# A change to a kernel

A Trainium2 kernel in raw Bass. Each change is traced through the code before it is run; then its result is given, and at the end why.

## The inputs

From the reference program:

~~~python
kernel_name = 'mk_audio_tower_d1_tok_audfeat768_r4_da238d'
~~~

The reference program's inputs, by name, type and shape:

~~~text
x: float32 [64, 256, 192]
L0_tok_W_w: float32 [192, 192]
L0_tok_W_b: float32 [192]
L0_tok_b: float32 [192]
L0_tok_V_w: float32 [1, 192]
L0_tok_V_b: float32 [1]
L0_tok_P_w: float32 [192, 192]
L0_tok_P_b: float32 [192]
L0_attn_basis_w: float32 [64, 192]
L0_attn_core: float32 [64, 64]
L0_attn_head_residual: float32 [12, 64, 64]
L0_attn_value_w: float32 [192, 192]
L0_attn_value_b: float32 [192]
L0_ffn_gate_weight: float32 [8, 192]
L0_ffn_gate_bias: float32 [8]
L0_ffn_w1: float32 [8, 128, 192]
L0_ffn_w2: float32 [8, 192, 128]
L0_ffn_w3: float32 [8, 128, 192]
L0_ffn_sw1: float32 [128, 192]
L0_ffn_sw2: float32 [192, 128]
L0_ffn_sw3: float32 [128, 192]
~~~

## The kernel

This version passes the check below. Parts that the changes do not touch are left out, as marked.

~~~python
import numpy as np
import concourse.bass as bass
from concourse import mybir
from contextlib import ExitStack
F32 = mybir.dt.float32
F16 = mybir.dt.float16
I32 = mybir.dt.int32
ALU = mybir.AluOpType
ACT = mybir.ActivationFunctionType
AX = mybir.AxisListType
B, S, D = 64, 256, 192
PL, STRIDE = 4, 2
P = (S - PL) // STRIDE + 1
NH, R = 12, 64
HD = D // NH
HV = HD + 1
U = 4
NU = NH // U
UW = U * P
NP = NH // 2
QW = NP * P
E, TOPK, G = 8, 2, 4
I = 128
NE = E + 1
CUT = D + 1 - 128
SHIFT = 2.0 ** 15
TB = 4
NG = B // TB
LAST = B + 14
# ... lines 30 to 36 stand in the diff
FFN_MAX, FFN_ROW, FFN_TOP, FFN_ALL, FFN_SCALES = 14, 17, 17, 20, 20
EARLY = (E, 0)
HI_SPLITS = {21 + m: (("w2", "w3", "w1")[m // 2], EARLY[m % 2]) for m in range(6)}
LO_SPLITS = {23: ("w2", E, 0), 24: ("w2", 0, 0)}
LO_SPLITS.update({25 + m: (("w3", "w1")[m // 4], EARLY[m // 2 % 2], m % 2) for m in range(8)})
OVERWRITES = {18: (2, 2), 27: (4, 6), 45: (6, 10)}
HI_TILES = {4: "w3", 6: "w1", 8: "w2"}
LO_TILES = {7: ("w3", 0), 8: ("w3", 1), 9: ("w1", 0), 10: ("w1", 1), 11: ("w2", 0)}
def tile_of(n):
    return (n, E) if n < NG else ((n - NG) % NG, (n - NG) // NG)
def next_expert(n):
    e = (n - NG) // NG + 1
    return e if n >= NG and e < E else None
def his(e):
    return 6 + 3 * e
def los(e):
    return 10 + 5 * e
# ... lines 54 to 58 left out
    for it in range(LAST):
# ... lines 60 to 62 left out
def audio_tower(nc, x, x_t, w_tok, b_tok, v_tok, vb_tok, p_tok, attn_w, attn_vb, core, head_res,
                gate_w, gate_b, w1, w3, w2, eye, out):
    with ExitStack() as ctx:
# ... lines 66 to 77 left out
        eye_s = sb("eye_s", [128, 128])
        eye16 = sb("eye16", [128, 128], F16)
        AW = 128 + D
        attn_hi = sb("attn_hi", [128, 3, AW], F16)
        attn_lo = sb("attn_lo", [128, 2, AW], F16)
# ... lines 83 to 89 left out
        head_hi = sb("head_hi", [128, NP, 128], F16)
        head_lo = sb("head_lo", [128, NP, 128], F16)
        stage = sb("stage", [128, 64 * 53])
        gate_raw = sb("gate_raw", [128, 3, E])
        head_raw = stage[:, 0:NH * R].rearrange("p (h s) -> p h s", h=NH)
# ... lines 95 to 97 left out
        NSC = 7
        BASIS, VALUE, GATE, HEADS, W1, W3, W2 = range(NSC)
        amax = sb("amax", [128, NSC])
# ... lines 101 to 105 left out
        amax_diag = sb("amax_diag", [4, 4])
        ones_row = sb("ones_row", [4, 128])
        power = sb("power", [128, NSC])
        inverse = sb("inverse", [128, NSC])
# ... lines 110 to 123 left out
        pooled = sb("pooled", [P, 2, D + 1])
# ... lines 125 to 145 left out
        attn_raw = q_a[:].rearrange("p a n -> p (a n)").bitcast(F32)[:, 0:3 * AW].rearrange("p (a n) -> p a n", a=3)
# ... lines 147 to 169 left out
        inner_lo = over_b[:, 4 * GW:6 * GW].rearrange("p (a n) -> p a n", a=2)
        zd = q_pair[:].rearrange("p a n -> p (a n)").rearrange("p (r n) -> p r n", r=3)
        HALF = GW // 2
        sizes = (("sig", E), ("biased", E), ("masked", E), ("rank", E), ("cmp", E),
                 ("group", G), ("group_rank", G), ("group_cmp", G), ("norm", 1))
        room, at = {}, 0
        for name, width in sizes:
            room[name] = stage[0:P, at:at + B * width].rearrange("p (b e) -> p b e", e=width)
            at += B * width
        sig, biased, masked, rank, comp = (room[n] for n in ("sig", "biased", "masked", "rank", "cmp"))
        group, group_rank, group_cmp, norm = (room[n] for n in ("group", "group_rank", "group_cmp", "norm"))
        tok_bank, pool_bank, lat_bank, turn_bank = (bank(n) for n in ("tok_b", "pool_b", "lat_b_", "turn_b"))
        q_bank, max_bank, s_bank, ctx_bank = (bank(n) for n in ("q_bank", "max_b", "s_bank", "ctx_b"))
        banks = [tok_bank, pool_bank, lat_bank, s_bank, q_bank, max_bank, ctx_bank, turn_bank]
        att_ps = turn_bank[0:P, 0:NU * 128].rearrange("p (h d) -> p h d", d=32)
        lat16 = lat_bank[:, :].bitcast(F16)
# ... lines 186 to 192 stand in the diff
            "tok_psum", "pooledT_psum", "h_psum", "z1T_psum", "lat_psum",
            "val_psum", "q_psum", "max_psum", "s_psum", "ctx_psum", "maxT_psum", "att_psum",
            "z2T_psum", "logit_psum",
            "tanh_done", "win_exp", "pooledT_copied", "h_copied", "xn1", "z1T_copied", "lat_hi", "q_hi",
            "exp_done", "maxT_copied", "ctxT_copied", "xn2", "z2_hi", "z2T_copied",
            "score_done", "win_max_done", "win_z_done", "win_r_done", "stats1", "mv1", "lat_lo", "val_done",
            "q_lo", "max_done", "max_hi", "max_hl_done", "recip_done", "att_done", "res_done", "stats2", "mv2",
            "logits_copied",
            "prod_done", "half_done", "pooled_done", "vpe_done", "rstd_done", "shift1", "shift2",
            "z1_hi", "z1_done", "z2_done", "lat_copied",
            "gate_tanh", "gate_step", "ranks_started", "h1_psum", "h3_psum", "silu_done", "inner_done",
            "inner_hi_done", "inner_lo_done", "y_psum", "acc_done", "last_acc", "stored",
        )}
        block = ctx.enter_context(nc.Block())
        @block.sync
        def _(sp):
# ... lines 209 to 246 left out
            for dst, src in ((v_tok_s[:], v_tok), (vb_s[:], vb_tok), (eye_s[:], eye)):
                sp.dma_start(dst, src).then_inc(s["tok_params"], 16)
            load_frames(0)
            sp.dma_start(head_raw, head_res).then_inc(s["head_params"], 16)
            sp.dma_start(core_raw, core).then_inc(s["head_params"], 16)
            load_tokens(1)
            for dst, src in ((attn_raw, attn_w), (gate_raw[:], gate_w)):
# ... lines 254 to 258 left out
            def step(it):
# ... lines 260 to 270 left out
                if it == FFN_ROW:
                    sp.wait_ge(s["ffn_amax"], 10)
                    sp.dma_start(amax_row[:].rearrange("o (p c) -> o p c", c=3), amax[:, W1:NSC]
                                 ).then_inc(s["ffn_rows"], 16)
                if it == FFN_ALL:
                    sp.wait_ge(s["ffn_top"], 1)
                    sp.dma_start(amax_all[:, W1:NSC], amax_top_ffn[:].unsqueeze(1).to_broadcast([1, 128, 3])
                                 ).then_inc(s["ffn_all"], 16)
# ... lines 279 to 301 left out
            def store(first, count):
                for rows in (slice(0, 112), slice(112, P)):
# ... lines 304 to 325 left out
        def _(pool):
            for m, (place, value) in enumerate((
# ... lines 328 to 331 left out
                pool.memset(place, value).then_inc(s["consts"], 1)
                pool.wait_ge(s["consts"], m + 1)
            def weigh(n):
                if on(n):
                    pool.wait_ge(s["win_exp"], n + 1)
                    pool.wait_ge(s[f"wins_in{n % 2}"], 16 * (n // 2 + 1))
                    pool.tensor_tensor(wins[0:P, n % 2, :, :], wins[0:P, n % 2, :, :],
                                       win_e[:, n % 2, :].unsqueeze(2).to_broadcast([P, PL, D]),
                                       ALU.mult).then_inc(s["prod_done"], 1)
# ... lines 341 to 373 left out
            def first_shift(n):
                if on(n):
                    pool.wait_ge(s["rstd_done"], n + 1)
                    pool.tensor_scalar(shift[:, n % 2, 0:1], mv[:, n % 2, 0, 0:1], rstd[:, n % 2, 0:1], -1.0,
                                       ALU.mult, ALU.mult).then_inc(s["shift1"], 1)
            def second_shift(n):
                if LAG <= n < B + LAG:
                    pool.wait_ge(s["rstd_done"], n + 1)
                    pool.tensor_scalar(shift[:, n % 2, 1:2], mv[:, n % 2, 1, 0:1], rstd[:, n % 2, 1:2], -1.0,
                                       ALU.mult, ALU.mult).then_inc(s["shift2"], 1)
# ... lines 384 to 389 left out
            def first_lo(n):
                if on(n):
                    pool.wait_ge(s["z1_hi"], n + 1)
                    pool.tensor_tensor(z1[:, n % 2, D:2 * D], xn1[:, n % 2, :], z1[:, n % 2, 0:D],
                                       ALU.subtract).then_inc(s["z1_done"], 1)
# ... lines 395 to 398 left out
            def second_lo(n):
                if on(n):
                    pool.wait_ge(s["xn2"], n + 1)
                    pool.wait_ge(s["z2_hi"], n + 1)
                    pool.tensor_tensor(z2[:, n % 2, D:2 * D], xn2[:, n % 2, :], z2[:, n % 2, 0:D],
                                       ALU.subtract).then_inc(s["z2_done"], 1)
            def inner_los(n, half_):
                for m in range(2):
# ... lines 407 to 409 left out
                    part = slice(m * HALF, (m + 1) * HALF)
                    pool.tensor_tensor(inner_lo[:, half_, part], inner[:, half_, part], inner_hi[:, half_, part],
                                       ALU.subtract).then_inc(s["inner_lo_done"], 1)
            def step(it):
# ... lines 414 to 424 left out
                if it in HI_SPLITS:
                    name, e = HI_SPLITS[it]
                    pool.wait_ge(s["ffn_scaled"], 1)
                    if name == "w2":
                        pool.tensor_scalar(w2_hi[:, e, :], w2_raw[:, e, :], inverse[:, W2:W2 + 1], None,
                                           ALU.mult).then_inc(s["ffn_hi"], 1)
                    else:
                        c, raw, hi, lo = ffn[name]
                        cols = slice(e * I, (e + 1) * I)
                        pool.tensor_scalar(hi[:, :, cols], raw[:, :, cols], inverse[:, c:c + 1], None,
                                           ALU.mult).then_inc(s["ffn_hi"], 1)
# ... lines 436 to 447 left out
        def _(act):
# ... lines 449 to 460 left out
            def copy_pooledT(n):
                if on(n):
# ... lines 463 to 465 left out
                    act.activation(pooledT[:, n % 2, :], pool_bank[:, 0:2 * P],
                                   ACT.Copy).then_inc(s["pooledT_copied"], 1)
            def copy_h(n):
                if on(n):
                    act.wait_ge(s["h_psum"], n + 1)
                    act.wait_ge(s["win_r_done"], n + 1)
                    act.activation(res[:, n, :], pool_bank[0:P, 0:D], ACT.Copy,
                                   scale=win_r[:, n % 2, :]).then_inc(s["h_copied"], 1)
            def first_norm(n):
                if on(n):
# ... lines 476 to 478 left out
                    act.activation(xn1[:, n % 2, :], res[:, n, :], ACT.Identity, bias=shift[:, n % 2, 0:1],
                                   scale=rstd[:, n % 2, 0:1]).then_inc(s["xn1"], 1)
            def copy_z1T(n):
                if on(n):
# ... lines 483 to 486 left out
                    act.activation(z1T[:, n % 2, :, :], lat16[:, 0:384].rearrange("p (c n) -> p c n", c=3)[:, :, 0:P],
                                   ACT.Copy).then_inc(s["z1T_copied"], 1)
            def latent_low_rows(n):
                if on(n):
# ... lines 491 to 493 left out
                    act.activation(lat_d[R:128, n % 2, P:2 * P], lat_bank[R:128, 0:P], ACT.Copy)
            def latent_high_rows(n):
                if on(n):
                    act.activation(lat_d[0:R, n % 2, 0:P], lat_bank[0:R, 0:P], ACT.Copy)
            def latent_again(n):
                if on(n):
                    if n >= RING:
                        act.wait_ge(s["s_psum"], NU * (n - RING + 1))
                    act.activation(lat_a[0:R, n % RING, :], lat_bank[0:R, 0:P], ACT.Copy).then_inc(s["lat_hi"], 1)
            def query_hi(u, n):
                if on(n):
# ... lines 505 to 507 left out
                    act.activation(q_pair[:, n % 2, u * 2 * P:(u + 1) * 2 * P], q_bank[:, 0:2 * P],
                                   ACT.Copy).then_inc(s["q_hi"], 1)
            def copy_maxT(n):
                if on(n):
# ... lines 512 to 514 left out
                    act.activation(max_hlT[:, n % 2, :], lat16[0:2 * NH, 0:P], ACT.Copy).then_inc(s["maxT_copied"], 1)
            def exps(u, n):
                if on(n):
                    if u == 0 and n == 0:
                        act.wait_ge(s["heads_ready"], 1)
# ... lines 520 to 522 left out
                    act.activation(probs[:, (NU * n + u) % 4, :], s_bank[0:P, 0:UW], ACT.Exp,
                                   scale=exp_scale[0:P, :]).then_inc(s["exp_done"], 1)
            def copy_ctxT(n):
                if on(n):
# ... lines 527 to 529 left out
                    act.activation(ctxT[:, n % 2, :], ctx_bank[:, 0:NU * P], ACT.Copy).then_inc(s["ctxT_copied"], 1)
            def second_norm(n):
                if on(n):
                    act.wait_ge(s["shift2"], n + 1)
                    if n >= 2:
                        act.wait_ge(s["z2_done"], n - 1)
                    act.activation(xn2[:, n % 2, :], res[:, n, :], ACT.Identity, bias=shift[:, (n + LAG) % 2, 1:2],
                                   scale=rstd[:, (n + LAG) % 2, 1:2]).then_inc(s["xn2"], 1)
            def second_hi(n):
                if on(n):
                    act.wait_ge(s["shift2"], n + 1)
                    if n >= 2:
                        act.wait_ge(s["z2T_psum"], n - 1)
                    act.activation(z2[:, n % 2, 0:D], res[:, n, :], ACT.Identity, bias=shift[:, (n + LAG) % 2, 1:2],
                                   scale=rstd[:, (n + LAG) % 2, 1:2]).then_inc(s["z2_hi"], 1)
            def copy_z2T(n):
                if on(n):
                    act.wait_ge(s["z2T_psum"], n + 1)
                    if n in OVERWRITES:
                        act.wait_ge(s["ffn_hi"], OVERWRITES[n][0])
# ... lines 550 to 555 stand in the diff
                    act.wait_ge(s["inner_done"], 2 * (n - 1))
                act.activation(silu[:, half_, :], banks[half_][:, 0:TB * P], ACT.Silu,
                               scale=power[:, W1:W1 + 1]).then_inc(s["silu_done"], 1)
            def inner_his(n, half_):
                for m in range(2):
                    act.wait_ge(s["inner_done"], 2 * n + m + 1)
                    if n >= 2 and m == 0:
                        act.wait_ge(s["y_psum"], n - 1)
                    part = slice(m * HALF, (m + 1) * HALF)
                    act.activation(inner_hi[:, half_, part], inner[:, half_, part],
                                   ACT.Copy).then_inc(s["inner_hi_done"], 1)
            def step(it):
                copy_ctxT(it - 11)
                query_hi(2, it - 9)
                copy_z1T(it - 8)
                exps(0, it - 10)
                second_hi(it - 12)
                latent_low_rows(it - 8)
                latent_high_rows(it - 8)
                latent_again(it - 8)
                second_norm(it - 12)
                exps(1, it - 10)
                copy_h(it - 6)
                query_hi(0, it - 8)
                copy_maxT(it - 9)
                exps(2, it - 10)
                first_norm(it - 7)
                window_exp(it - 3)
                query_hi(1, it - 8)
# ... lines 585 to 590 stand in the diff
                elif part == "w3":
                    act.dma_start(w3_raw, w3.rearrange("p (a n) -> p a n", a=3)).then_inc(s["w3_params"], 16)
                elif part == "w1":
                    act.dma_start(w1_raw, w1.rearrange("p (a n) -> p a n", a=3)).then_inc(s["w1_params"], 16)
                if it == B + 11:
                    silus(0, 0)
                if it == B + 12:
                    inner_his(0, 0)
                    silus(1, 1)
                if it == B + 13:
                    inner_his(1, 1)
            walk(step)
            act.wait_ge(s["logits_copied"], B)
            act.activation(logits[:], logits[:], ACT.Tanh, scale=gate_scale[0:P, :]).then_inc(s["gate_tanh"], 1)
            def expert_hi(name, e):
                if name == HI_TILES[4]:
                    act.wait_ge(s[f"expert_in{e % 2}"], 16 * 3 * ((e + 1) // 2))
                if name == "w2":
                    act.activation(w2_hi[:, e, :], again["w2"][:, e % 2, :], ACT.Copy,
                                   scale=inverse[:, W2:W2 + 1]).then_inc(s["ffn_hi"], 1)
                else:
                    c, raw, hi, lo = ffn[name]
                    act.activation(hi[:, :, e * I:(e + 1) * I], again[name][:, e % 2, :, :], ACT.Copy,
                                   scale=inverse[:, c:c + 1]).then_inc(s["ffn_hi"], 1)
# ... lines 615 to 620 left out
        def _(dve):
            prepared = [0]
            def link(ins):
                prepared[0] += 1
                ins.then_inc(s["prep"], 1)
                dve.wait_ge(s["prep"], prepared[0])
            def scale_of(c0, c1):
                link(dve.tensor_scalar(amax_all[:, c0:c1], amax_all[:, c0:c1], 2.0 ** -100, None, ALU.max))
                link(dve.tensor_scalar(power[:, c0:c1].bitcast(I32), amax_all[:, c0:c1].bitcast(I32),
                                       0x7F800000, None, ALU.bitwise_and))
                link(dve.reciprocal(inverse[:, c0:c1], power[:, c0:c1]))
            def split(hi, lo, raw, lo_raw, hi_part, c):
                link(dve.tensor_scalar(hi, raw, inverse[:, c:c + 1], None, ALU.mult))
                link(dve.scalar_tensor_tensor(lo, lo_raw, inverse[:, c:c + 1], hi_part, ALU.mult, ALU.subtract))
            link(dve.memset(ctx_bank[:, :], 0.0))
            dve.wait_ge(s["tok_params"], 16 * 5)
            link(dve.tensor_copy(eye16[:], eye_s[:]))
            dve.tensor_tensor(w_tok_s[96:128, 1, :], w_tok_s[96:128, 1, :], b_tok_s[96:128, :],
                              ALU.add).then_inc(s["tok_ready"], 1)
            def biggest(c, src, axis):
                return dve.tensor_reduce(amax[:, c:c + 1], src, axis, ALU.max, apply_absolute_value=True)
            def make_heads():
                dve.wait_ge(s["head_params"], 16 * 2)
                link(dve.tensor_reduce(head_sum, head_raw.rearrange("p h s -> p s h"), AX.X, ALU.add))
                link(dve.tensor_tensor(core_raw, core_raw, head_sum, ALU.subtract))
                link(dve.tensor_scalar(core_raw, core_raw, 1.0 / NH, None, ALU.mult))
                link(dve.tensor_tensor(head_raw, head_raw, core_raw.unsqueeze(1).to_broadcast([128, NH, R]),
                                       ALU.add))
            def measure_attn():
                dve.wait_ge(s["attn_params"], 16 * 5)
                link(biggest(BASIS, attn_raw[:, 0:2, 0:128], AX.XY))
                link(biggest(VALUE, attn_raw[:, 0:2, 128:AW], AX.XY))
                link(biggest(GATE, gate_raw[:, 0:2, :], AX.XY))
                biggest(HEADS, head_raw, AX.XY).then_inc(s["amax_part"], 1)
            def spread_amax():
                dve.wait_ge(s["amaxT_psum"], 1)
                link(dve.tensor_reduce(amax_top[:], s_bank[0:4, 0:128], AX.X, ALU.max))
                link(dve.tensor_scalar(amax_top[:], amax_top[:], 2.0 ** -100, None, ALU.max))
                link(dve.tensor_scalar(amax_top[:].bitcast(I32), amax_top[:].bitcast(I32), 0x7F800000, None,
# ... lines 660 to 673 stand in the diff
                dve.tensor_scalar(gate_scale[:], power[:, GATE:GATE + 1], 0.5, None,
# ... lines 675 to 681 stand in the diff
            def measure(name, m):
                dve.wait_ge(s[f"{name}_params"], 16)
                if name == "w2":
                    src, c = w2_raw[:, 3 * m:3 * m + 3, :], W2
                else:
                    src, c = ffn[name][1][:, 0:2, m * FW // 9:(m + 1) * FW // 9], ffn[name][0]
                col = 3 * (c - W1) + m
                dve.tensor_reduce(amax_ffn[:, col:col + 1], src, AX.XY, ALU.max,
                                  apply_absolute_value=True).then_inc(s["ffn_amax"], 1)
            def join_amax():
                dve.wait_ge(s["ffn_amax"], 9)
                dve.tensor_reduce(amax[:, W1:NSC], amax_ffn[:].rearrange("p (k c) -> p k c", c=3), AX.X,
                                  ALU.max).then_inc(s["ffn_amax"], 1)
            def top_amax():
                dve.wait_ge(s["ffn_rows"], 16)
                dve.tensor_reduce(amax_top_ffn[:], amax_row[:].rearrange("o (p c) -> o c p", c=3), AX.X,
                                  ALU.max).then_inc(s["ffn_top"], 1)
            def scale_ffn():
                dve.wait_ge(s["ffn_all"], 16)
                scale_of(W1, NSC)
                link(dve.tensor_scalar(inner_scale[:], inverse[:, W1:W1 + 1], 0.25, None, ALU.mult))
                link(dve.tensor_tensor(down_scale[:], power[:, W1:W1 + 1], power[:, W3:W3 + 1], ALU.mult))
                link(dve.tensor_tensor(down_scale[:], down_scale[:], power[:, W2:W2 + 1], ALU.mult))
                dve.tensor_scalar(down_scale[:], down_scale[:], 4.0, None, ALU.mult).then_inc(s["ffn_scaled"], 1)
            def lo_half(name, e, half_, raw):
                c = {"w1": W1, "w3": W3, "w2": W2}[name]
                if name == "w2":
                    out_, left, hi_part, rows = w2_lo[:, e, :], raw, w2_hi[:, e, :], slice(0, 128)
                else:
                    hi, lo = ffn[name][2:4]
                    cols = slice(e * I, (e + 1) * I)
                    rows, src = ((slice(0, 128), 0) if half_ == 0 else
                                 (slice(0, R), 1) if name == "w1" else (slice(R, 128), 2))
                    out_, left, hi_part = lo[rows, half_, cols], raw[rows, src, :], hi[rows, src, cols]
                dve.scalar_tensor_tensor(out_, left, inverse[rows, c:c + 1], hi_part,
                                         ALU.mult, ALU.subtract).then_inc(s["ffn_lo"], 1)
# ... lines 718 to 722 left out
                lo_half(name, e, half_, again[name][:, e % 2])
            def score_token(c, n):
                if on(n):
                    if c == 0:
                        dve.wait_ge(s["tanh_done"], n + 1)
                        if n >= 2:
                            dve.wait_ge(s["win_exp"], n - 1)
                    ins = dve.tensor_tensor_reduce(
                        out=dot[:, c, :], in0=tok_bank[:, c * D:(c + 1) * D], in1=v_tok_s[:], scale=1.0,
                        scalar=vb_s[:, 0:1], op0=ALU.mult, op1=ALU.add, accum_out=score[:, n % 2, c:c + 1])
                    if c == 1:
                        ins.then_inc(s["score_done"], 1)
            def window_max(n):
                if on(n):
                    dve.wait_ge(s[f"shifted{n % 2}"], 16 * (n // 2 + 1))
                    dve.tensor_reduce(win_top[:, n % 2, :], score[0:P, n % 2, :], AX.X, ALU.max,
# ... lines 739 to 744 stand in the diff
                    dve.tensor_reduce(pooled[:, n % 2, D:D + 1], win_e[:, n % 2, :], AX.X,
                                      ALU.add).then_inc(s["win_z_done"], 1)
            def window_recip(n):
                if on(n):
                    dve.wait_ge(s["win_z_done"], n + 1)
                    if n >= 2:
                        dve.wait_ge(s["h_copied"], n - 1)
                    dve.reciprocal(win_r[:, n % 2, :], pooled[:, n % 2, D:D + 1]).then_inc(s["win_r_done"], 1)
            def first_stats(n):
                if on(n):
                    dve.wait_ge(s["h_copied"], n + 1)
                    if n >= 1:
                        dve.wait_ge(s["mv1"], n)
                    dve.bn_stats(stats[:, 0, :], res[:, n, :]).then_inc(s["stats1"], 1)
            def first_mean(n):
                if on(n):
# ... lines 761 to 764 left out
            def latent_lo(n):
                if on(n):
                    dve.wait_ge(s["lat_hi"], n + 1)
                    dve.tensor_tensor(lat_a[R:128, n % RING, :], lat_bank[R:128, 0:P], lat_d[R:128, n % 2, P:2 * P],
                                      ALU.subtract).then_inc(s["lat_lo"], 1)
            def value_copy(n):
                if on(n):
# ... lines 772 to 774 left out
                    dve.scalar_tensor_tensor(
                        vals[:, n % 2, :, 0:HD], max_bank[0:P, 0:D].rearrange("p (h d) -> p h d", d=HD),
                        power[0:P, VALUE:VALUE + 1], value_b[0:P, :].rearrange("p (h d) -> p h d", d=HD),
                        ALU.mult, ALU.add).then_inc(s["val_done"], 1)
            def query_lo(u, n):
                if on(n):
                    dve.wait_ge(s["q_hi"], NU * n + u + 1)
                    cols = slice(u * 2 * P, (u + 1) * 2 * P)
                    dve.tensor_tensor(q_lows[:, n % 2, cols], q_bank[:, 0:2 * P], q_pair[:, n % 2, cols],
                                      ALU.subtract).then_inc(s["q_lo"], 1)
# ... lines 785 to 790 left out
            def max_hi(n):
                if on(n):
# ... lines 793 to 795 left out
                    dve.tensor_scalar(max_hl[:, n % 2, 0:NH], row_max[:, n % 2, :], -1.0 / SHIFT, None,
                                      ALU.mult).then_inc(s["max_hi"], 1)
            def max_lo(n):
                if on(n):
                    dve.wait_ge(s["max_hi"], n + 1)
                    dve.scalar_tensor_tensor(max_hl[:, n % 2, NH:2 * NH], row_max[:, n % 2, :], -1.0 / SHIFT,
                                             max_hl[:, n % 2, 0:NH], ALU.mult, ALU.subtract
                                             ).then_inc(s["max_hl_done"], 1)
            def attention_recip(n):
                if on(n):
                    dve.wait_ge(s["att_psum"], n + 1)
                    dve.reciprocal(recip[:], att_ps[:, :, HD]).then_inc(s["recip_done"], 1)
            def attention_scale(n):
                if on(n):
                    dve.wait_ge(s["recip_done"], n + 1)
                    dve.tensor_tensor(att_ps[:, :, 0:HD], att_ps[:, :, 0:HD],
                                      recip[:].unsqueeze(2).to_broadcast([P, NH, HD]),
                                      ALU.mult).then_inc(s["att_done"], 1)
# ... lines 814 to 835 left out
            def inners(n, half_):
                dve.wait_ge(s["silu_done"], n + 1)
                dve.wait_ge(s["h3_psum"], n + 1)
                for m in range(2):
                    part = slice(m * HALF, (m + 1) * HALF)
                    dve.scalar_tensor_tensor(inner[:, half_, part], banks[2 + half_][:, part], inner_scale[:],
                                             silu[:, half_, part], ALU.mult, ALU.mult).then_inc(s["inner_done"], 1)
            def accumulate(n, g, e, half_):
# ... lines 844 to 846 left out
                for b in range(TB):
# ... lines 848 to 850 left out
                    ins = dve.scalar_tensor_tensor(r, y, weight, r, ALU.mult, ALU.add)
# ... lines 852 to 855 left out
            def step(it):
# ... lines 857 to 862 left out
                second_mean(it - 11)
                value_copy(it - 9)
                first_stats(it - 6)
                window_recip(it - 4)
                query_lo(0, it - 8)
                window_max(it - 3)
                gate_logits(it - 14)
                first_mean(it - 6)
                maxima(0, it - 8)
                window_sum(it - 3)
                query_lo(1, it - 8)
                score_token(0, it - 1)
                maxima(1, it - 8)
                score_token(1, it - 1)
                query_lo(2, it - 8)
                attention_recip(it - 10)
# ... lines 879 to 887 stand in the diff
                    split_heads()
                if it in CHUNKS:
                    measure(*CHUNKS[it])
                if it == FFN_MAX:
                    join_amax()
                if it == FFN_TOP:
                    top_amax()
                if it == FFN_SCALES:
                    scale_ffn()
                if it in LO_SPLITS:
                    split_lo(*LO_SPLITS[it])
                if it == B + 11:
                    inners(0, 0)
                if it == B + 13:
                    inners(1, 1)
            walk(step)
# ... lines 904 to 908 left out
            def compare(out_, val, tmp, n, d):
                then(dve.tensor_tensor(tmp[:, :, 0:n - d], val[:, :, 0:n - d], val[:, :, d:n], ALU.is_ge))
                then(dve.tensor_tensor(out_[:, :, d:n], out_[:, :, d:n], tmp[:, :, 0:n - d], ALU.add))
                then(dve.tensor_tensor(out_[:, :, 0:n - d], out_[:, :, 0:n - d], tmp[:, :, 0:n - d], ALU.subtract))
            def of_group(values):
                return (values.rearrange("p b g -> p (b g)").unsqueeze(2).to_broadcast([P, B * G, E // G]))
            def gate_part(m):
                pair = biased.rearrange("p b (g e) -> p b g e", e=E // G)
                in_pairs = masked.rearrange("p b (g e) -> p (b g) e", e=E // G)
                if m == 0:
                    dve.wait_ge(s["gate_tanh"], 1)
                    then(dve.tensor_scalar(sig, logits[:], 0.5, 0.5, ALU.mult, ALU.add))
# ... lines 921 to 930 left out
                elif m == 4:
                    then(dve.tensor_scalar(group_cmp, group_rank, 1.5, None, ALU.is_lt))
                    then(dve.tensor_scalar(group, group_cmp, 1e30, -1e30, ALU.mult, ALU.add))
                elif m == 5:
                    then(dve.tensor_tensor(in_pairs, biased.rearrange("p b (g e) -> p (b g) e", e=E // G),
                                           of_group(group_cmp), ALU.mult))
# ... lines 937 to 939 left out
                elif m == 5 + E:
                    then(dve.scalar_tensor_tensor(masked, rank, TOPK - 0.5, sig, ALU.is_lt, ALU.mult))
                    then(dve.tensor_reduce(norm[:, :, 0], masked, AX.X, ALU.add))
                elif m == 6 + E:
                    then(dve.tensor_scalar(norm, norm, 1e-6, None, ALU.add))
                    then(dve.reciprocal(norm, norm))
                    then(dve.tensor_scalar(norm, norm, down_scale[0:P, :], None, ALU.mult))
                else:
                    then(dve.tensor_tensor(choice[:], masked, norm.to_broadcast([P, B, E]), ALU.mult))
# ... lines 949 to 963 left out
        def _(pe):
            def mm(out_, lhsT, rhs, start=True, stop=True):
                return pe.matmul(out_, lhsT, rhs, start=start, stop=stop)
            def split_product(out_, left, right):
                terms = [(0, 0), (1, 0), (2, 0), (0, 1), (1, 1)]
                for m, (tile, lo) in enumerate(terms):
# ... lines 970 to 976 left out
            def token_layer(c, n):
                if on(n):
                    if c == 0:
                        if n == 0:
                            pe.wait_ge(s["consts"], 1)
                            pe.wait_ge(s["tok_ready"], 1)
                        pe.wait_ge(s[f"xT_in{n % 2}"], 16 * (n // 2 + 1))
                        if n >= 1:
                            pe.wait_ge(s["score_done"], n)
                    for tile, k in enumerate((KT, KT + 1)):
                        last = mm(tok_bank[:, c * D:(c + 1) * D], xT[0:k, n % 2, tile, c * 128:(c + 1) * 128],
                                  w_tok_s[0:k, tile, :], start=(tile == 0), stop=(tile == 1))
                    if c == 1:
                        last.then_inc(s["tok_psum"], 1)
            def bank_free(*readers):
                for done, n in readers:
# ... lines 993 to 1002 stand in the diff
                if on(n):
                    bank_free(*readers)
                    pe.wait_ge(s["pooled_done"], n + 1)
                    pe.wait_ge(s["win_z_done"], n + 1)
                    for tile, at in enumerate((0, CUT)):
                        last = pe.transpose(pool_bank[:, tile * P:(tile + 1) * P], pooled[:, n % 2, at:at + 128],
                                            eye_s[0:P, 0:P])
                    last.then_inc(s["pooledT_psum"], 1)
            def pooled_layer(n, *readers):
                if on(n):
                    bank_free(*readers)
                    if n == 0:
                        pe.wait_ge(s["attn_params"], 16 * 5)
                    pe.wait_ge(s["pooledT_copied"], n + 1)
                    for tile in range(2):
                        last = mm(pool_bank[0:P, 0:D], pooledT[:, n % 2, tile * P:(tile + 1) * P], p_tok_s[:, tile, :],
# ... lines 1019 to 1025 left out
            def latent_layer(n, *readers):
                if on(n):
                    if n == 0:
                        pe.wait_ge(s["attn_ready"], 1)
                    bank_free(*readers)
                    pe.wait_ge(s["z1T_copied"], n + 1)
                    split_product(lat_bank[:, 0:P], lambda tile, lo: (attn_lo if lo else attn_hi)[:, tile, 0:128],
# ... lines 1033 to 1038 left out
            def queries(u, n):
                if on(n):
                    if u == 0 and n == 0:
                        pe.wait_ge(s["heads_ready"], 1)
# ... lines 1043 to 1046 left out
                    for k in range(2):
                        o = q_bank[:, k * P:(k + 1) * P]
                        mm(o, head_hi[:, 2 * u + k, :], lat_a[:, n % RING, :], stop=False)
                        last = mm(o, head_lo[:, 2 * u + k, :], lat_a[:, n % RING, :], start=False)
# ... lines 1051 to 1062 left out
            def value_layer(n, u, before):
                if on(n):
                    if n == 0:
                        pe.wait_ge(s["attn_ready"], 1)
# ... lines 1067 to 1069 left out
                    split_product(max_bank[0:P, 0:D], lambda tile, lo: z1T[:, n % 2, tile, :],
                                  lambda tile, lo: (attn_lo if lo else attn_hi)[:, tile, 128:AW]
                                  ).then_inc(s["val_psum"], 1)
            def scores(u, n):
                if on(n):
# ... lines 1075 to 1081 left out
                    cols = slice(u * UW, (u + 1) * UW)
                    mm(s_bank[0:P, 0:UW], lat_a[:, n % RING, :], q_a[:, n % RING, cols], stop=False)
                    mm(s_bank[0:P, 0:UW], lat_b[:, n % RING, :], q_b[:, n % RING, cols],
# ... lines 1085 to 1097 left out
            def attention_transposes(n, *readers):
                if on(n):
                    bank_free(*readers)
                    pe.wait_ge(s["ctxT_copied"], n + 1)
                    for u in range(NU):
                        last = pe.transpose(turn_bank[0:P, u * 128:(u + 1) * 128], ctxT[:, n % 2, u * P:(u + 1) * P],
                                            eye_s[:])
# ... lines 1105 to 1122 left out
            def full_row(n, first, opens):
                g, e = tile_of(n)
                z = z2T[:, TB * g:TB * g + TB, :, :]
                cols = slice(e * I, (e + 1) * I)
                hi, lo, read, each, done = ((w3_hi, w3_lo, "inner_done", 2, "h3_psum") if first else
# ... lines 1128 to 1131 left out
                mm(h, hi[:, 0, cols], z[:, :, 0, :], start=opens, stop=False)
                mm(h, hi[:, 1, cols], z[:, :, 1, :], start=False, stop=False)
                mm(h, hi[:, 2, cols], z[:, :, 2, :], start=False, stop=False)
# ... lines 1135 to 1140 left out
            def half_rows(n, opens):
                g, e = tile_of(n)
                z = z2T[:, TB * g:TB * g + TB, :, :]
                cols = slice(e * I, (e + 1) * I)
# ... lines 1145 to 1154 left out
            def down(n, e, half_):
                if n >= 2:
                    pe.wait_ge(s["acc_done"], n - 1)
                for b in range(TB):
# ... lines 1159 to 1161 left out
                    cols = slice(b * P, (b + 1) * P)
# ... lines 1163 to 1166 left out
            def step(it):
                max_transpose(it - 9, (s["lat_lo"], it - 8), (s["z1T_copied"], it - 8), (s["maxT_copied"], it - 10))
                scores(2, it - 10)
                gate_layer(it - 14, (s["res_done"], it - 11), (s["z2T_copied"], it - 14), (s["logits_copied"], it - 15))
                token_layer(1, it - 1)
                max_scores(0, it - 8, vals_before=it - 9)
                queries(1, it - 8)
                second_transposes(it - 13, (s["logits_copied"], it - 14), (s["res_done"], it - 11), (s["z2T_copied"], it - 14))
                pooled_transposes(it - 5, (s["h_copied"], it - 6), (s["pooledT_copied"], it - 6))
                weighted(it - 10)
                max_scores(1, it - 8)
                queries(2, it - 8)
                first_transposes(it - 7, (s["maxT_copied"], it - 9), (s["lat_lo"], it - 8), (s["z1T_copied"], it - 8))
                scores(0, it - 9)
                attention_transposes(it - 10, (s["z2T_copied"], it - 13), (s["logits_copied"], it - 14), (s["res_done"], it - 11))
                max_scores(2, it - 8)
                latent_layer(it - 7, (s["z1T_copied"], it - 7), (s["maxT_copied"], it - 9), (s["lat_lo"], it - 8))
                token_layer(0, it)
                scores(1, it - 9)
# ... lines 1186 to 1191 stand in the diff
                    wait_all(("score_done", B), ("maxT_copied", B), ("lat_lo", B), ("z2T_copied", TB),
                             ("ffn_hi", his(0)), ("ffn_lo", los(0)))
                    full_row(0, 0, True)
                if it == B + 9:
                    full_row(0, 2, True)
                if it == B + 10:
                    wait_all(("h_copied", B), ("exp_done", NU * B), ("z2T_copied", 3 * TB))
                    half_rows(0, False)
                    half_rows(1, True)
                if it == B + 11:
                    full_row(1, 0, False)
                if it == B + 12:
                    full_row(1, 2, False)
                if it == B + 13:
                    wait_all(("q_lo", NU * B), ("max_done", NU * B), ("val_done", B), ("ctxT_copied", B))
                    down(0, E, 0)
# ... lines 1208 to 1256 left out
        "core": np.tile(v["L0_attn_core"], (2, 1)),
# ... lines 1258 to 1275 left out
~~~

## The check

Each version is built for the chip and then run in the instruction-level simulator with its race detector on. The run must end, and the outputs must be finite and agree with the reference within bounds. A version can fail by a data race, a semaphore race, a deadlock, NaN or inf, wrong values, a read of memory that it has not written, or a refusal by the build. The simulator fills memory that was never written with NaN and refuses most reads of bytes that still belong to an earlier tile. The race detector takes semaphore waits and drains, with what follows from them, as order. Queue order serves between TensorE's matmuls and transposes, except in the row-tile case below; on another engine it does not order a compute instruction's write after an earlier compute instruction's read, whatever the distance. It also counts as data races, when nothing orders them, two engines on one PSUM bank and 32-partition quadrant, reads included; two matmuls from different row tiles of one tiling mode into one bank and quadrant; and two Pool instructions in which different Q7 cores both read or both write the same 16 partitions, the cores being counted from each operand's start partition. A wait on an engine's compute instruction covers its earlier compute instructions. Most reads of SBUF or PSUM bytes last written under another tensor's name are refused, padding included.

## Change 1, to the kernel above

~~~diff
--- before.py
+++ after.py
@@ -30,7 +30,7 @@
 KT = D // 2
 LAG = 4
 RING = 3
-HEADS_MADE, AMAX_SPREAD, ATTN_SPLIT, HEADS_SPLIT = 1, 2, 3, 4
+HEADS_MADE, ATTN_MEASURED, AMAX_TURNED, AMAX_SPREAD, ATTN_SPLIT, HEADS_SPLIT = 1, 2, 3, 4, 5, 6
 LOADS = {2: "w2", 3: "w3", 5: "w1"}
 CHUNKS = {5: ("w2", 0), 6: ("w2", 1), 7: ("w2", 2), 8: ("w3", 0), 9: ("w3", 1), 10: ("w3", 2),
           11: ("w1", 0), 12: ("w1", 1), 13: ("w1", 2)}
@@ -186,7 +186,7 @@
         turn16 = turn_bank[:, :].bitcast(F16)
         s = {n: sem(n) for n in (
             "tok_params", "attn_params", "head_params", "w1_params", "w3_params", "w2_params",
-            "amax_part", "amaxT_psum", "amax_diag", "amax_psum", "ffn_amax", "ffn_rows", "ffn_top", "ffn_all", "prep", "consts", "tok_ready", "attn_ready", "heads_ready", "ffn_scaled",
+            "amax_part", "amaxT_psum", "amax_diag", "amax_psum", "attn_scaled", "attn_his", "ffn_amax", "ffn_rows", "ffn_top", "ffn_all", "prep", "consts", "tok_ready", "attn_ready", "heads_ready", "ffn_scaled",
             "ffn_hi", "ffn_lo", "expert_in0", "expert_in1", "zd_in0", "zd_in1", "zd_in2",
             "xT_in0", "xT_in1", "wins_in0", "wins_in1", "shifted0", "shifted1",
             "max_rows0", "max_rows1", "max_rows2", "spread0", "spread1", "spread2",
@@ -550,6 +550,13 @@
                         act.wait_ge(s["ffn_lo"], OVERWRITES[n][1])
                     act.activation(z2T[:, n, :, :], turn16[:, 0:384].rearrange("p (c n) -> p c n", c=3)[:, :, 0:P],
                                    ACT.Copy).then_inc(s["z2T_copied"], 1)
+            def high_halves():
+                act.wait_ge(s["attn_scaled"], 1)
+                pair_raw = head_raw.rearrange("p (q a) s -> p q (a s)", a=2)
+                for hi, raw, c in ((attn_hi[:, :, 0:128], attn_raw[:, :, 0:128], BASIS),
+                                   (attn_hi[:, :, 128:AW], attn_raw[:, :, 128:AW], VALUE),
+                                   (head_hi[:], pair_raw, HEADS)):
+                    act.activation(hi, raw, ACT.Copy, scale=inverse[:, c:c + 1]).then_inc(s["attn_his"], 1)
             def silus(n, half_):
                 act.wait_ge(s["h1_psum"], n + 1)
                 if n >= 2:
@@ -585,6 +592,8 @@
                 tanh(it - 1)
                 copy_pooledT(it - 5)
                 copy_z2T(it - 13)
+                if it == AMAX_SPREAD:
+                    high_halves()
                 part = LOADS.get(it)
                 if part == "w2":
                     act.dma_start(w2_raw, w2).then_inc(s["w2_params"], 16)
@@ -660,14 +669,16 @@
                                        ALU.bitwise_and))
                 dve.tensor_tensor(amax_diag[:], eye_s[0:4, 0:4], amax_top[:].to_broadcast([4, 4]),
                                   ALU.mult).then_inc(s["amax_diag"], 1)
-            def split_attn():
+            def scale_attn():
                 dve.wait_ge(s["amax_psum"], 1)
                 link(dve.tensor_copy(power[:, 0:4], s_bank[:, 128:132]))
-                link(dve.reciprocal(inverse[:, 0:4], power[:, 0:4]))
-                split(attn_hi[:, :, 0:128], attn_lo[:, :, 0:128], attn_raw[:, :, 0:128],
-                      attn_raw[:, 0:2, 0:128], attn_hi[:, 0:2, 0:128], BASIS)
-                split(attn_hi[:, :, 128:AW], attn_lo[:, :, 128:AW], attn_raw[:, :, 128:AW],
-                      attn_raw[:, 0:2, 128:AW], attn_hi[:, 0:2, 128:AW], VALUE)
+                dve.reciprocal(inverse[:, 0:4], power[:, 0:4]).then_inc(s["attn_scaled"], 1)
+            def split_attn():
+                dve.wait_ge(s["attn_scaled"], 1)
+                for m, (part, c) in enumerate(((slice(0, 128), BASIS), (slice(128, AW), VALUE))):
+                    dve.wait_ge(s["attn_his"], m + 1)
+                    link(dve.scalar_tensor_tensor(attn_lo[:, :, part], attn_raw[:, 0:2, part], inverse[:, c:c + 1],
+                                                  attn_hi[:, 0:2, part], ALU.mult, ALU.subtract))
                 link(dve.memset(gate_hl[:, 2, 1, :], 0.0))
                 split(gate_hl[:, :, 0, :], gate_hl[:, 0:2, 1, :], gate_raw[:], gate_raw[:, 0:2, :],
                       gate_hl[:, 0:2, 0, :], GATE)
@@ -675,7 +686,9 @@
                                   ALU.mult).then_inc(s["attn_ready"], 1)
             def split_heads():
                 pair_raw = head_raw.rearrange("p (q a) s -> p q (a s)", a=2)
-                split(head_hi[:], head_lo[:], pair_raw, pair_raw, head_hi[:], HEADS)
+                dve.wait_ge(s["attn_his"], 3)
+                link(dve.scalar_tensor_tensor(head_lo[:], pair_raw, inverse[:, HEADS:HEADS + 1], head_hi[:],
+                                              ALU.mult, ALU.subtract))
                 link(dve.tensor_tensor(exp_scale[:], power[:, BASIS:BASIS + 1], power[:, BASIS:BASIS + 1], ALU.mult))
                 link(dve.tensor_tensor(exp_scale[:], exp_scale[:], power[:, HEADS:HEADS + 1], ALU.mult))
                 dve.tensor_scalar(exp_scale[:], exp_scale[:], R ** -0.5, None, ALU.mult).then_inc(s["heads_ready"], 1)
@@ -739,6 +752,8 @@
                                       negate=True).then_inc(s["win_max_done"], 1)
             def window_sum(n):
                 if on(n):
+                    if n == 0:
+                        dve.wait_ge(s["consts"], 12)
                     dve.wait_ge(s["win_exp"], n + 1)
                     if n >= 2:
                         dve.wait_ge(s["pooledT_psum"], n - 1)
@@ -879,9 +894,12 @@
                 maxima(2, it - 8)
                 if it == HEADS_MADE:
                     make_heads()
+                if it == ATTN_MEASURED:
+                    measure_attn()
+                if it == AMAX_TURNED:
+                    spread_amax()
                 if it == AMAX_SPREAD:
-                    measure_attn()
-                    spread_amax()
+                    scale_attn()
                 if it == ATTN_SPLIT:
                     split_attn()
                 if it == HEADS_SPLIT:
@@ -993,10 +1011,11 @@
                     if on(n):
                         pe.wait_ge(done, n + 1)
                         return
+            def turn_amax():
+                pe.wait_ge(s["amax_part"], 1)
+                pe.transpose(s_bank[0:4, 0:128], amax[:, 0:4], eye_s[:]).then_inc(s["amaxT_psum"], 1)
             def spread_amax():
                 pe.wait_ge(s["consts"], 12)
-                pe.wait_ge(s["amax_part"], 1)
-                pe.transpose(s_bank[0:4, 0:128], amax[:, 0:4], eye_s[:]).then_inc(s["amaxT_psum"], 1)
                 pe.wait_ge(s["amax_diag"], 1)
                 mm(s_bank[:, 128:132], ones_row[:], amax_diag[:]).then_inc(s["amax_psum"], 1)
             def pooled_transposes(n, *readers):
@@ -1186,6 +1205,8 @@
                 pooled_layer(it - 5, (s["pooledT_copied"], it - 5), (s["h_copied"], it - 6))
                 value_layer(it - 8, 2, it - 8)
                 queries(0, it - 7)
+                if it == AMAX_TURNED:
+                    turn_amax()
                 if it == AMAX_SPREAD:
                     spread_amax()
                 if it == B + 8:
~~~

### Trace

1. Hunks in order.
- Phase constants become HEADS_MADE 1, ATTN_MEASURED 2, AMAX_TURNED 3, AMAX_SPREAD 4, ATTN_SPLIT 5, HEADS_SPLIT 6.
- Two semaphores are added, `attn_scaled` and `attn_his`.
- ACT gains `high_halves`, which writes `attn_hi` (two column parts) and `head_hi` from `attn_raw`, `head_raw` and `inverse`. It is called at it=4 before the `LOADS` branch.
- DVE `split_attn` is divided into `scale_attn` (power, inverse) and a low-half part; `split_heads` loses its high write.
- `window_sum` waits for `consts` 12 at n=0.
- DVE calls move: measure at 2, spread at 3, scale at 4, split at 5, heads at 6.
- PE `spread_amax` loses the transpose and the `amax_part` wait to `turn_amax`, called at it=3; `spread_amax` runs at it=4.

2. Do the phases deadlock? At it=2 DVE issues `measure_attn`, which ends in `amax_part`=1; apart from DVE's own `prep` counts under `link`, only DMA counts are waited for there. PE at it=3 runs its whole step first. `token_layer(0, 3)` waits for `score_done` 3, which comes from `score_token(1, 2)` in DVE's it=3, and that line stands before `spread_amax()`. So PE reaches `turn_amax`, finds `amax_part` 1, and raises `amaxT_psum`. DVE's `spread_amax` then proceeds and raises `amax_diag`.

3. At it=4, PE `token_layer(0, 4)` needs `score_done` 4, from DVE `score_token(1, 3)`, again ahead of `scale_attn`. PE then runs `spread_amax`: `consts` 12, `amax_diag` 1, matmul, `amax_psum`. DVE `scale_attn` waits for that and raises `attn_scaled`. ACT at it=4 has issued `window_exp(1)` and `tanh(3)` before `high_halves`, so DVE's score and window work is not held behind ACT's new wait. At it=5 DVE waits for `attn_his` 1 and 2, which ACT raises in it=4. At it=6 it waits for 3. No cycle appears among these.

4. Are the consumers still after the results? `latent_layer(0)` is PE it=7 and waits for `attn_ready`, raised in DVE it=5. `queries(0, 0)` is also PE it=7 and waits for `heads_ready`, raised in DVE it=6. DVE in it=6 needs `h_copied` 1 for `first_stats(0)`, which comes from ACT `copy_h(0)` at it=6, after PE `pooled_layer(0)` at it=5. None of those needs `heads_ready`. `value_layer(0)` and `exps(0, 0)` come at it=8 and it=10. The two-iteration delay fits without blocking.

5. Does ACT see finished sources? `attn_raw` comes by DMA; DVE waited for `attn_params` 80 in `measure_attn`, and that precedes `attn_scaled`. `head_raw` was last written by `make_heads`, under `link`. `inverse[:, 0:4]` is written by the instruction that increments `attn_scaled`, and `power` before it is linked. ACT's `act.wait_ge(s["attn_scaled"], 1)` therefore orders all three reads. DVE readers of the same bytes do not conflict with reads.

6. Does DVE read ACT's output in order? The BASIS low part follows `attn_his` 1, VALUE follows 2, heads follow 3. The Trainium skill's PSUM page states that ScalarE queues are strict FIFO, and the increments are attached to the producing activations, so each count names one instruction. DVE's own `inverse` write has `dve.wait_ge(s["attn_scaled"], 1)` before the reads; this closes the same-engine read-after-write that used to rest on `link`.

7. Does PE see ACT's `attn_hi` and `head_hi`? PE waits for `attn_ready`, incremented by DVE after the waits for `attn_his` 1 and 2. `heads_ready` follows `attn_his` 3. The order is transitive from ACT through DVE to PE, for every tile of both tensors.

8. Overlays: `attn_raw` lies in `q_a`, `head_raw` in `stage`. The writers of `q_a` are in lines left out. Its contents derive from the queries, and PE `queries(0, 0)` waits for `heads_ready`, itself after ACT's last read through `attn_his` 3. So data-dependent refills of `q_a` are ordered. `stage` is reused by the routing at the tail. The raw expert addresses are not printed; `OVERWRITES` ties them to `z2T`, which gives no sign of meeting `attn_raw` or `head_raw`.

9. PSUM: `turn_amax` writes `s_bank[0:4, 0:128]`. DVE reads it after `amaxT_psum`; PE's matmul into `s_bank[:, 128:132]` waits for `amax_diag`, which DVE raises after the linked read. DVE's `tensor_copy` of 128:132 waits for `amax_psum`. The next printed writer is `scores(0, 0)` at it=9, after PE has waited for `attn_ready`. The single-shot matmul and the transpose have no open group to disturb. No two engines meet in the bank.

10. The moved `consts` wait: is `turn_amax` short of it? It reads `amax` and `eye_s`. `amax_part` comes from DVE, which earlier waited for `tok_params` 80, so `eye_s` has landed, and the four columns were written, three linked and the last incrementing. `ones_row` is needed only in `spread_amax`, which kept its `consts` 12.

11. Who leaned on the earlier `consts` order? Formerly DVE learned of `consts` 12 at it=2 through PE; now at it=4, except for the new explicit wait in `window_sum(0)` at it=3. In the gap, DVE runs `window_max(0)`, which wholly writes `win_top[:, 0, :]` from shifted scores, and ACT runs `window_exp(0)`. The memset list is left out, so whether either touches one of its places cannot be read; both write complete results. The wait itself cannot hang, since Pool issues its memsets first, without outside waits among the printed lines, and PE already demanded 12.

12. Operands: ACT Copy with a `[128, 1]` scale is already the form in `expert_hi`. Shapes agree: `[128, 3, 128]`, `[128, 3, 192]`, `[128, 6, 128]`, fp32 to fp16 in SBUF. The ScalarE page gives `func(scale * in + bias)` in FP32, and the scale is a reciprocal of a power of two, so the high half is the same rounding as DVE's product. Tile 2 of `attn_hi` is still written, and `attn_lo` takes tiles 0 and 1 as before.

13. Weighing: no fault was found. The riskiest new access is ACT's read of `attn_raw` and `head_raw` against later reuse of those bytes; it is closed by `dve.wait_ge(s["attn_his"], 3)` before `heads_ready`. The remaining doubt is the hidden memset list and the `consts` order of step 11. The forecast is a pass.

Verdict before the run: it passes the check (chance of passing: 86 in 100).

### Result

The version passed the check. It also gave the right result on a Trainium2 chip.

## Why change 1 passed

A near version failed with a data race:

~~~text
RaceCondition: Single-core race (core 0)
WRITE(pooled) without proper synchronization with prior op WRITE(pooled) which is Pool instruction #6, but this WRITE is only synchronized with Pool instructions through #5.
Prior Instruction I-1483 :  PL Memset wait:S[consts]>=1 out=[dt.float32@pooled_set+192:[[386, 127], [193, 2]]] mode=Const constant=1065353216  update:S[consts]++1
Current Instruction I-8965 : DVE TensorReduce wait:S[win_exp]>=1 out=[dt.float32@pooled_set+192:[[386, 127], [1, 1]]] in=[dt.float32@win_e_set:[[8, 127], [1, 4]]] op=AluOpType.add axis=AxisListType.X  update:S[win_z_done]++1
  F
~~~

From that version to this one (the hunks that bear on the fault; 7 others are left out):

~~~diff
--- before.py
+++ after.py
@@ -740,4 +753,6 @@
             def window_sum(n):
                 if on(n):
+                    if n == 0:
+                        dve.wait_ge(s["consts"], 12)
                     dve.wait_ge(s["win_exp"], n + 1)
                     if n >= 2:
~~~

The weak place is the removal of `consts` from the path to DVE. In the kernel before the change, PE's `spread_amax` at it=2 waited for `consts` 12 ahead of the transpose that raises `amaxT_psum`. DVE waits on that at it=2, so `window_sum(0)` at it=3 came after all twelve constants.

After the change `turn_amax` raises `amaxT_psum` without that wait. Apart from the added wait, `consts` 12 reaches DVE in the printed lines only through `amax_psum` at it=4. In addition, DVE's `spread_amax()` now stands at it=3, behind `window_sum(it - 3)`.

The near version lacked the added `dve.wait_ge(s["consts"], 12)`. Its message names the pair: I-1483, a Pool memset of 1.0 over column D of both halves of `pooled`, and I-8965, the DVE TensorReduce that writes that column at n=0. DVE was synchronised with Pool through #5 only, and the memset is #6. Nothing ordered the two writes.

The new wait orders the first `window_sum`, and later ones follow on the same queue behind that wait. The rule comes from the checker text and the message: two engines' writes to the same bytes need a semaphore path.

The other hunks of that diff are not named by the message.

The trace in hindsight. The forecast was right. Step 11 decided it: it found that DVE's knowledge of `consts` 12 moved from it=2 to it=4, and that `window_sum(0)` at it=3 got its own wait. Step 11 did not learn that a memset writes `pooled`, because the list is left out; the message supplies it. Step 13 named ACT's read of `attn_raw` and `head_raw` as the riskiest access, while the fault that the near version shows lay in `pooled`. Step 8 rested on left-out writers of `q_a` and on raw expert addresses. The simulator pass settles, for the checker, its doubt and step 11's about `win_top` and `window_exp(0)`; the reported chip run gave the right result.

To carry over. When a wait is moved behind an instruction whose semaphore others take, list every engine that learned of the earlier writes through that semaphore, and check that each first access to those bytes has another path, as `window_sum(0)` has here.
